# Final residual sum and layer norm: every tile pair summed on TensorE over eight PSUM banks, with GpSimd statistics finished two pairs at a time

A Trainium2 kernel in raw Bass, reviewed for correctness before it was run.

## The reference

~~~python
import numpy as np
import jax
import jax.numpy as jnp
def _softmax(x, axis=-1):
    return jax.nn.softmax(x, axis=axis)
def _gelu(x):
    return jax.nn.gelu(x, approximate=True)
def _silu(x):
    return jax.nn.silu(x)
def _sigmoid(x):
    return jax.nn.sigmoid(x)
def _layernorm(x, axis=-1, eps=1e-05):
    m = jnp.mean(x, axis=axis, keepdims=True)
    v = jnp.var(x, axis=axis, keepdims=True)
    return (x - m) / jnp.sqrt(v + eps)
def _scatter_add(tgt, idx, src, axis=0):
    return tgt.at[idx].add(src)
def _segment_sum(src, seg, n):
    return jax.ops.segment_sum(src, seg, n)
kernel_name = 'mk_gnn_resnorm_d2_gnn_r8_ed14ac'
def setup_inputs(seed: int=0):
    np.random.seed(seed)
    _w = jnp.asarray
    def _rec_inputs():
        import jax
        import jax.numpy as jnp
        _gk = jax.random.key(seed)
        x = -0.0003713 + 1 * jax.random.normal(jax.random.fold_in(_gk, 1), (6250, 256), jnp.float32)
        _s = jax.random.randint(jax.random.fold_in(_gk, 2), (50000,), 0, 6250, jnp.int32)
        _d = jax.random.randint(jax.random.fold_in(_gk, 3), (50000,), 0, 6250, jnp.int32)
        _loop = jnp.arange(6250, dtype=jnp.int32)
        src = jnp.concatenate([_s, _d, _loop])
        dst = jnp.concatenate([_d, _s, _loop])
        _o = jnp.argsort(dst, stable=True)
        src = src[_o]
        dst = dst[_o]
        edge_type_8 = jax.random.randint(jax.random.fold_in(_gk, 12), (106250,), 0, 8, jnp.int32)
        return (x, src, dst, edge_type_8)
    x, src, dst, edge_type_8 = _rec_inputs()
    def _L0_gnn_setup():
        import jax, jax.numpy as jnp
        import numpy as np
        N_NODES = 6250
        N_EDGES = 100000
        D_IN = 256
        D_OUT = 256
        key = jax.random.key(seed)
        k1, k2, k3, k4 = jax.random.split(key, 4)
        bound = 1.0 / np.sqrt(D_IN)
        vertex_features = jax.random.normal(k1, (N_NODES, D_IN), dtype=jnp.float32)
        edge_index = jax.random.randint(k2, (2, N_EDGES), 0, N_NODES, dtype=jnp.int32)
        w0 = jax.random.uniform(k3, (D_IN, D_OUT), minval=-bound, maxval=bound, dtype=jnp.float32)
        w1 = jax.random.uniform(k4, (D_IN, D_OUT), minval=-bound, maxval=bound, dtype=jnp.float32)
        return {'vertex_features': vertex_features, 'edge_index': edge_index, 'w0': w0, 'w1': w1}
    _L0_gnn_all = _L0_gnn_setup()
    _L0_gnn_in = {k: v for k, v in _L0_gnn_all.items() if k in ('w0', 'w1')}
    del _L0_gnn_all
    def _L1_gnn_setup():
        import jax, jax.numpy as jnp
        import numpy as np
        N, E, R, H, D = (3750, 37500, 8, 8, 32)
        IN_F = 256
        NEG_SLOPE = 0.2
        key = jax.random.key(seed)
        k = jax.random.split(key, 6)
        x = jax.random.normal(k[0], (N, IN_F), dtype=jnp.float32)
        W = jax.random.normal(k[1], (R, H * D, IN_F), dtype=jnp.float32) * 0.05
        attn_src = jax.random.normal(k[2], (H, D), dtype=jnp.float32) * 0.1
        attn_dst = jax.random.normal(k[3], (H, D), dtype=jnp.float32) * 0.1
        edge_index = jax.random.randint(k[4], (2, E), 0, N, dtype=jnp.int64) if jax.config.read('jax_enable_x64') else jax.random.randint(k[4], (2, E), 0, N, dtype=jnp.int32)
        edge_type = jax.random.randint(k[5], (E,), 0, R, dtype=edge_index.dtype)
        return dict(x=x, W=W, attn_src=attn_src, attn_dst=attn_dst, edge_index=edge_index, edge_type=edge_type)
    _L1_gnn_all = _L1_gnn_setup()
    _L1_gnn_in = {k: v for k, v in _L1_gnn_all.items() if k in ('W', 'attn_src', 'attn_dst')}
    del _L1_gnn_all
    return {'x': x, 'src': src, 'dst': dst, 'edge_type_8': edge_type_8, 'L0_gnn_w0': _L0_gnn_in['w0'], 'L0_gnn_w1': _L0_gnn_in['w1'], 'L1_gnn_W': _L1_gnn_in['W'], 'L1_gnn_attn_src': _L1_gnn_in['attn_src'], 'L1_gnn_attn_dst': _L1_gnn_in['attn_dst']}
def reference(x, src, dst, edge_type_8, L0_gnn_w0, L0_gnn_w1, L1_gnn_W, L1_gnn_attn_src, L1_gnn_attn_dst):
    import jax
    import jax.numpy as jnp
    def _L0_gnn_ref(vertex_features, edge_index, w0, w1):
        import jax, jax.numpy as jnp
        import numpy as np
        N_NODES = 6250
        N_EDGES = 100000
        D_IN = 256
        D_OUT = 256
        w0_features = vertex_features @ w0
        w1_features = vertex_features @ w1
        dst, src = (edge_index[0], edge_index[1])
        messages = w1_features[src]
        neighbours = jax.ops.segment_sum(messages, dst, num_segments=vertex_features.shape[0])
        return jax.nn.relu(w0_features + neighbours)
    def _L1_gnn_ref(x, W, attn_src, attn_dst, edge_index, edge_type):
        import jax, jax.numpy as jnp
        import numpy as np
        N, E, R, H, D = (3750, 37500, 8, 8, 32)
        IN_F = 256
        NEG_SLOPE = 0.2
        n = x.shape[0]
        r = W.shape[0]
        h, d = attn_src.shape
        h_all = jnp.einsum('nf,rof->rno', x, W).reshape(r, n, h, d)
        src, dst = (edge_index[0], edge_index[1])
        h_src = h_all[edge_type, src]
        h_dst = h_all[edge_type, dst]
        scores = jnp.einsum('ehd,hd->eh', h_src, attn_src) + jnp.einsum('ehd,hd->eh', h_dst, attn_dst)
        scores = jnp.where(scores > 0, scores, NEG_SLOPE * scores)
        amax = jnp.maximum(jax.ops.segment_max(scores, dst, num_segments=n), 0.0)
        w = jnp.exp(scores - amax[dst])
        denom = jax.ops.segment_sum(w, dst, num_segments=n) + 1e-12
        w = w / denom[dst]
        msg = h_src * w[..., None]
        out = jax.ops.segment_sum(msg, dst, num_segments=n)
        return out.reshape(n, h * d)
    edge_index = jnp.stack([src, dst])
    x = _layernorm(x + _L0_gnn_ref(x, edge_index, L0_gnn_w0, L0_gnn_w1), axis=-1)
    x = _layernorm(x + _L1_gnn_ref(x, L1_gnn_W, L1_gnn_attn_src, L1_gnn_attn_dst, edge_index, edge_type_8), axis=-1)
    return x
_drawn_inputs = setup_inputs
def setup_inputs(seed=0):
    import zlib
    import numpy as np
    out = dict(_drawn_inputs(seed))
    spreads = {}
    factors = {}
    for name, (base, spread) in spreads.items():
        noise = np.random.default_rng([zlib.crc32(name.encode()), seed]).standard_normal(out[name].shape)
        drawn = base * np.exp(spread * noise) if base else spread * noise
        out[name] = jnp.asarray(drawn.astype(out[name].dtype))
    for name, factor in factors.items():
        out[name] = (out[name] * factor).astype(out[name].dtype)
    return out
~~~

## The kernel before

This version passed the check below.

Parts that the change does not touch are left out, as marked.

~~~python
from contextlib import ExitStack
import concourse.bass as bass
from concourse import mybir
P = 128
F32 = mybir.dt.float32
BF16 = mybir.dt.bfloat16
F16 = mybir.dt.float16
I32 = mybir.dt.int32
ALU = mybir.AluOpType
ACT = mybir.ActivationFunctionType
X = mybir.AxisListType.X
BIG = 1.0e30
NO_NODE = 8191.0
LN_EPS = 1e-5
DEN_EPS = 1e-12
SLOPE = 0.2
def graph_layers(nc, x, xT, src, dst, etype, w0, w1, W, WT, attn_src, attn_dst, out):
    N, D = x.shape
    E = src.shape[0]
    R = W.shape[0]
    H, HD = attn_src.shape
    DC = D // P
    NT = -(-N // P) + 1
    NT += NT % 2
    NP_ = NT * P
    ET = -(-E // P)
    TAIL = E - (ET - 1) * P
    B = P // H
    NB = -(-(ET + NT - 2) // B)
    STEPS = B * NB
    BLK = -(-STEPS // P)
    KP = BLK * P
    FULL = (ET - 1) // P
    REST = (ET - 1) - FULL * P
    RH = R * H
    AW = D + H
    KW = 2 * P + 2
    SLOTS = B + 1
    assert D == H * HD and B * H == P
    BK = NT // 2
    SPAN = 2 * P
    KR = BLK * P
    FULLR = E // KR
    PP = 2
    TBG = PP * BLK
    TB = 2 * TBG
    NBT = -(-(-(-E // KR)) // (2 * PP))
    NG2 = 2 * NBT
    HC = P // 4
    WW = (TBG * P + BK * (2 * HC - 2)) // HC
    NPAIR = -(-BK // 2)
    HIGH = 4096
    SIDES = P // HC
    COLS = -(-((E + BK * (P - 1)) // P) // 8) * 8
    NG = COLS // 4
    RING = 5
    SEL = 3
    OH = COLS // 2
    MASKED = 9
    EARLY = 6
    GOES_AT, Q_AT = 35, 40
    assert WW <= P and COLS <= KR and OH <= 512 and E <= P * KR and NP_ * 512 < 2 ** 24
    assert WW * HC < HIGH and HIGH * HIGH <= 2 ** 24 and KR < HIGH and NPAIR <= 16
    assert OH % 4 == 0 and OH <= 512 and NT - 1 - Q_AT <= NBT // 2 and 2 * NBT * PP <= P
    def dram(name, shape, dt):
        return nc.dram_tensor(name, shape, dt, kind="Internal").ap()
# ... lines 67 to 77 left out
    with ExitStack() as ctx:
        def sb(name, shape, dt):
            return ctx.enter_context(nc.sbuf_tensor(name, shape, dt))
        def sem(name):
            return ctx.enter_context(nc.semaphore(name))
        nodes = sb("nodes", [P, NT * AW], F32)
        RW = 25600
        region = sb("region", [P, RW], F32)
        ZW = 4864 + NT * RH
        edge_z = sb("edge_z", [P, ZW], F32)
        type_t = sb("type_t", [P, KP], F32)
        local_t = sb("local_t", [P, KP], F32)
        idx_t = sb("idx_t", [P, KP], I32)
        ident = sb("ident", [P, P], F32)
        iota_row = sb("iota_row", [P, P], F32)
        iota_n = sb("iota_n", [P, SPAN], F32)
        pick = sb("pick", [P, H * SLOTS], F32)
        ones = sb("ones", [P, 1], F32)
        part = sb("part", [P, 1], F32)
        minus_half = sb("minus_half", [P, 2], F32)
        iota8 = sb("iota8", [P, R], F32)
        tile_row = sb("tile_row", [1, KP], I32)
        bucket_row = sb("bucket_row", [1, KR], I32)
        wab = sb("wab", [P, DC, 2 * RH], F32)
        job_row = sb("job_row", [1, 32], I32)
        ps = ctx.enter_context(nc.psum_tensor("ps", [P, 8, 512], F32))
        def view(base, at, *shape):
            n = 1
            for s in shape:
                n *= s
            v = base[:, at:at + n]
            names = "abcd"[:len(shape)]
            if len(shape) > 1:
# ... lines 111 to 142 left out
        GA = o
# ... lines 144 to 146 left out
        assert WW * BK <= 3 * KR
        def view16(base, at, *shape):
            n = 1
            for d in shape:
# ... lines 151 to 238 left out
        w_nat = [w_first[:, r, :, :] for r in range(R - 2)] + w_last
        assert (R - 2) * DC * D <= NT * RH and DC * D <= KP
        stats = [sb(f"stats{h}", [P, 6], F32) for h in range(2)]
        moments = [sb(f"moments{h}", [P, 2, 2], F32) for h in range(2)]
        veps = [sb(f"veps{h}", [P, 2], F32) for h in range(2)]
        rstd = [sb(f"rstd{h}", [P, 2], F32) for h in range(2)]
        acc = view(nodes, 0, NT * AW)
        o = 0
# ... lines 247 to 274 left out
        fm = view(edge_z, o, H); o += H
        x1_back = [view(edge_z, o + 2 * D * h, 2, D) for h in range(2)] + \
                  [view(edge_z, 4864 + 2 * D * h, 2, D) for h in range(6)]; o += 4 * D
        assert 12 * D <= NT * RH
        assert o <= 4864
        o = 0
        den = view(region, o, NT, H); o += NT * H
        rden = view(region, o, NT, H); o += NT * H
        res = [view(region, o + 2 * D * h, 2, D) for h in range(8)]; o += 16 * D
        fin = [view(region, o + D * h, D) for h in range(8)]; o += 8 * D
        minus_mean = [view(region, o + 2 * h, 2) for h in range(4)]; o += 8
        shift = [view(region, o + 2 * h, 2) for h in range(4)]; o += 8
        moments_at = [view(region, o + 4 * h, 2, 2) for h in range(4)]; o += 16
        veps_at = [view(region, o + 2 * h, 2) for h in range(4)]; o += 8
        rstd_at = [view(region, o + 2 * h, 2) for h in range(4)]; o += 8
        names = """pads_set edges_in acol_in w_in iotas setup sort_ps sort_in y_ps y_done y_kept bt_made masked counted v_made
            goes_made cells_made scans summed wp_made split_made grids_made at_made at_filled win_v win_a moved halves_made s_near s_made
            o_ps y_ready segs0 sel0_near sel0_made added0 pool_turns rows_stored firsts_made step_rows steps_stored
            tables_ps tables_out local_out lasts_io near_kept firsts_io kl_kept links_io links_made wT_in relu_made
            stats_made stats_seen aggr_made veps_made rstd_made xn_made xt_ps xts_made unit_made unit_copied h_stored jobs_made
            begun mask_made st_near st_made b_made prod_made bsel_made z_made zl_made turned sloped run_made
            hm_made lev_ps lev_in swept picked_made fore_made drop_made carry_kept peaked shifted factors fm_made fm_ps
            scaled exps w_turned w_ready aparts sel_made acc_zero msgs segs added den_made rden_made res_made sum_made
            x2_ps fin_made""".split()
        (pads_set, edges_in, acol_in, w_in, iotas, setup, sort_ps, sort_in, y_ps, y_done, y_kept, bt_made, masked,
         counted, v_made, goes_made, cells_made, scans, summed, wp_made, split_made, grids_made, at_made, at_filled, win_v, win_a, moved,
         halves_made, s_near, s_made, o_ps, y_ready, segs0, sel0_near, sel0_made, added0, pool_turns, rows_stored,
         firsts_made, step_rows, steps_stored, tables_ps, tables_out, local_out, lasts_io, near_kept, firsts_io,
         kl_kept, links_io, links_made, wT_in, relu_made, stats_made, stats_seen, aggr_made, veps_made, rstd_made,
         xn_made, xt_ps, xts_made, unit_made, unit_copied, h_stored, jobs_made, begun, mask_made, st_near, st_made,
         b_made, prod_made, bsel_made, z_made, zl_made, turned, sloped, run_made, hm_made, lev_ps, lev_in, swept,
         picked_made, fore_made, drop_made, carry_kept, peaked, shifted, factors, fm_made, fm_ps, scaled, exps,
         w_turned, w_ready, aparts, sel_made, acc_zero, msgs, segs, added, den_made, rden_made, res_made, sum_made,
         x2_ps, fin_made) = [sem(n) for n in names]
        xt_in = [sem(f"xt_in{h}") for h in range(2)]
        y_stored = [sem(f"y_stored{h}") for h in range(2)]
        x1_kept = [sem(f"x1_kept{h}") for h in range(2)]
        near_in = [sem(f"near_in{h}") for h in range(2)]
        kl_in = [sem(f"kl_in{h}") for h in range(2)]
        links_in = [sem(f"links_in{h}") for h in range(2)]
        x1_in = [sem(f"x1_in{h}") for h in range(8)]
        stored = [sem(f"stored{h}") for h in range(4)]
        gath0 = [sem(f"gath_first{s}") for s in range(RING)]
# ... lines 318 to 320 left out
        ITN = NT // 2
        assert NT % 2 == 0
        SU = {}
        PS = {"counts": 1, "v": 2, "goes": 3, "q": 4, "bucket": 5, "wab": 6}
        IN = {"v": 2, "goes": 3, "q": 5, "w_f": 6, "bucket": 8, "cells": 8, "wab": 11}
# ... lines 326 to 338 left out
        def y_tile_at(k):
            return Q_AT + k // 2 + 1 if k % 2 and Q_AT + k // 2 + 1 < NT else None
        def window_ready(eng, k):
            if on_scalar(k):
                eng.wait_ge(win_a, k // 4 + 1)
            else:
                eng.wait_ge(win_v, k - k // 4)
        AT = {"pads": 0, "wab": 1, "rows": 3, "firsts": 4, "tiles": 5, "gather": 19, "local": 22, "turn": 22, "edges": 26,
              "borders": 31, "whole": 36, "links": 43}
        USED = (E + BK * (P - 1)) // P
        NU = 10 * (BK - 1) + 6
        def done_at(t):
            return -(-(min(t + 1, BK - 1) * USED // (BK - 1)) // 4) - 1
        def turn_at(t):
            return done_at(t) + (9 if t < BK - 1 else 13)
        LATE = 25
        assert all(done_at(t) < NG for t in range(BK)) and done_at(BK - 2) == NG - 1
        def unit_at(t, k):
            return done_at(t) + (10 if t < BK - 1 else 19) + 9 * k // 10
# ... lines 358 to 360 left out
        def _(v):
# ... lines 362 to 367 left out
            v.memset(dst_i, 0).then_inc(pads_set, 1)
            v.memset(minus_half[:, :], -0.5).then_inc(pads_set, 1)
            v.wait_ge(iotas, 2)
            do(v.tensor_copy(iota_row[:, :], it_i[:, 0:P]))
# ... lines 372 to 517 left out
            def values_of(k):
                v.wait_ge(at_made, k + 1)
                if k >= 3:
                    v.wait_ge(moved, k - 2)
                v.tensor_tensor(at[k % 3][:, 0, :, :, :], same[k % 2], rows_of(v_high, k, HC), ALU.mult).then_inc(at_filled, 1)
                v.tensor_tensor(at[k % 3][:, 1, :, :, :], same[k % 2], rows_of(v_low, k, HC), ALU.mult).then_inc(at_filled, 1)
            def windows_of(k):
                if k >= 4:
# ... lines 526 to 651 left out
            def link_rows():
                NBX = KP // B
# ... lines 654 to 671 left out
            def node_sums(t, at_bucket):
                par = t % 2
                x1 = tmp[par]
                v.wait_ge(xt_in[par], 16 * (t // 2 + 1 + (ITN + 1 - par) // 2))
                v.wait_ge(added0, 4 * done_at(t) + 4)
                if t >= 2:
# ... lines 678 to 681 left out
                for h in range(2):
                    v.bn_stats(stats[h][:, :], x1[:, h, :]).then_inc(stats_made, 1)
                for h in range(2):
                    v.wait_ge(stats_made, 2 * t + h + 1)
                    v.sem_inc(stats_seen, 1)
                    v.bn_aggr(moments[par][:, h, :], stats[h][:, :]).then_inc(aggr_made, 1)
                v.wait_ge(aggr_made, 2 * t + 2)
                v.tensor_scalar(veps[par][:, :], moments[par][:, :, 1], LN_EPS, None, ALU.add).then_inc(veps_made, 1)
            def normalise(t):
                par = t % 2
                v.wait_ge(rstd_made, t + 1)
                if t >= 2:
                    v.wait_ge(xt_ps, t - 1)
                    v.wait_ge(x1_kept[par], 16 * (t // 2))
                for h in range(2):
                    v.tensor_scalar(xn[par][:, h, :], tmp[par][:, h, :], moments[par][:, h, 0:1],
                                    rstd[par][:, h:h + 1], ALU.subtract, ALU.mult).then_inc(xn_made, 1)
            pad_rows()
            v.wait_ge(jobs_made, 1)
# ... lines 701 to 703 left out
            for g in range(NG + LATE):
                if g < NG:
                    if g % 4 == 0:
                        some = min(16, COLS - 4 * g)
                        v.load(bucket_regs[0:some], bucket_row[0:1, 4 * g:4 * g + some])
                        bucket = [v.snap(r, min_val=0, max_val=BK - 1) for r in bucket_regs[0:some]]
# ... lines 710 to 716 left out
                if g == AT["local"]:
                    step_places()
                if AT["turn"] < g <= AT["turn"] + 2 * BLK and (g - AT["turn"]) % 2 == 0:
                    turned_places((g - AT["turn"]) // 2 - 1)
                if g == AT["edges"]:
# ... lines 722 to 728 left out
                for t in range(BK):
                    if g == done_at(t) + 1:
                        node_sums(t, jobs[t])
                    if g == done_at(t) + 8:
                        normalise(t)
            v.memset(acc, 0.0).then_inc(acc_zero, 1)
            v.wait_ge(h_stored, 16 * (NT - 1))
            for h in range(2):
                v.wait_ge(x1_kept[h], 16 * ((ITN + 1 - h) // 2))
            v.memset(back, 0.0)
            v.memset(lev, 0.0).then_inc(begun, 1)
            v.wait_ge(begun, 1)
            v.wait_ge(acc_zero, 1)
            v.sem_inc(peaked, 2)
            v.sem_inc(added, 4)
            v.sem_inc(carry_kept, 1)
            v.sem_inc(sum_made, 2)
            def mask(b):
                v.tensor_tensor(tmask[b % 2], type_t[:, ds(B * b, B)].unsqueeze(2).to_broadcast([P, B, R]),
                                iota8[:, :].unsqueeze(1).to_broadcast([P, B, R]), ALU.is_equal).then_inc(mask_made, 1)
            def select(b, half):
                v.wait_ge(mask_made, b + 1)
                v.wait_ge(b_made, 4 * b + 2 * half + 2)
                if b + half:
                    v.wait_ge(bsel_made, 2 * b + half)
                v.tensor_tensor(prod, ps[:, 5 + half, :].rearrange("p (u h r) -> p u h r", u=8, h=H),
# ... lines 755 to 762 left out
            def weigh(b, q):
                s = b % 4
                if q == 0:
                    v.wait_ge(w_turned, b + 1)
                v.tensor_tensor(rows[s][:, 4 * q:4 * q + 4, 0:D].rearrange("p u (h d) -> p u h d", h=H),
                                rows[s][:, 4 * q:4 * q + 4, 0:D].rearrange("p u (h d) -> p u h d", h=H),
                                w_turn[:, 4 * q:4 * q + 4, :].unsqueeze(3).to_broadcast([P, 4, H, HD]),
                                ALU.mult).then_inc(msgs, 1)
            def add_sum(b, q, u, tile):
                at = B * b + 4 * q + u
                v.wait_ge(segs, at + 65)
                v.wait_ge(added, at + 4)
                if q == 0 and u == 0:
                    v.wait_ge(scaled, 2 * b + 2)
                v.tensor_tensor(acc[:, ds(tile * AW, AW)], ps[:, u, 0:AW], acc[:, ds(tile * AW, AW)],
                                ALU.add).then_inc(added, 1)
            def rescale(b, tile):
                v.wait_ge(fm_ps, b + 1)
                v.wait_ge(segs, B * b + 65)
                v.wait_ge(added, B * b + 4)
                by = ps[:, 0, AW:AW + H]
                sums_at = acc[:, ds(tile * AW, D)].rearrange("p (h d) -> p h d", h=H)
                den_at = acc[:, ds(tile * AW + D, H)]
                v.scalar_tensor_tensor(out=sums_at, in0=by.unsqueeze(2).to_broadcast([P, H, HD]), scalar=1.0,
                                       in1=sums_at, op0=ALU.add, op1=ALU.mult).then_inc(scaled, 1)
                v.scalar_tensor_tensor(out=den_at, in0=by, scalar=1.0, in1=den_at,
                                       op0=ALU.add, op1=ALU.mult).then_inc(scaled, 1)
            tile_regs = [v.alloc_register(f"sum_tile{k}") for k in range(B)]
            def tiles_of(b, half):
# ... lines 792 to 795 left out
            def batch(i):
# ... lines 797 to 836 left out
                if a:
                    weigh(i - 1, 0)
                    v.tensor_copy(rows[(i - 1) % 4][:, :, D:AW], w_turn).then_inc(w_ready, 1)
                if o:
                    add_sum(i - 2, 3, 2, old[6])
# ... lines 842 to 908 left out
                    v.tensor_tensor(s_row[h], scores, peak, ALU.subtract).then_inc(shifted, 1)
            in_batches(batch)
            v.wait_ge(added, STEPS + 4)
            every = acc.rearrange("p (t n) -> p t n", n=AW)
            v.tensor_scalar(den, every[:, :, D:AW], DEN_EPS, None, ALU.add).then_inc(den_made, 1)
            v.wait_ge(den_made, 1)
            v.reciprocal(rden, den).then_inc(rden_made, 1)
            v.wait_ge(rden_made, 1)
            def mean_values(it):
                if it >= 8 and it % 2 == 0:
                    v.wait_ge(x2_ps, it // 2 - 3)
                elif it >= 8:
                    v.wait_ge(fin_made, 2 * it - 14)
                v.tensor_tensor(res[it % 8].rearrange("p t (h d) -> p t h d", h=H),
                                every[:, 2 * it:2 * it + 2, 0:D].rearrange("p t (h d) -> p t h d", h=H),
                                rden[:, 2 * it:2 * it + 2, :].unsqueeze(3).to_broadcast([P, 2, H, HD]),
                                ALU.mult).then_inc(res_made, 1)
            def add_first(it):
                v.wait_ge(res_made, it + 1)
                v.wait_ge(x1_in[it % 8], 16 * (it // 8 + 1))
                v.tensor_tensor(res[it % 8], res[it % 8], x1_back[it % 8], ALU.add).then_inc(sum_made, 1)
            def residual_stats(it):
                par = it % 2
                if par:
                    v.wait_ge(sum_made, it // 2 + 3)
                else:
                    v.wait_ge(x2_ps, it // 2 + 1)
                v.wait_ge(aggr_made, 2 * (ITN + it))
                for h in range(2):
                    v.bn_stats(stats[h][:, :], res[it % 8][:, h, :] if par else ps[:, it // 2 % 4, h * D:(h + 1) * D]).then_inc(stats_made, 1)
                if it >= 4:
                    v.wait_ge(rstd_made, ITN + 4 * (it - 4) + 4)
                for h in range(2):
                    v.wait_ge(stats_made, 2 * (ITN + it) + h + 1)
                    v.sem_inc(stats_seen, 1)
                    v.bn_aggr(moments_at[it % 4][:, h, :], stats[h][:, :]).then_inc(aggr_made, 1)
            mean_values(0)
            mean_values(1)
            for it in range(ITN):
                if it + 2 < ITN:
                    mean_values(it + 2)
                if it + 1 < ITN and it % 2 == 0:
                    add_first(it + 1)
                residual_stats(it)
        @block.sync
        def _(sp):
            for a, w in enumerate((w1, w0)):
                sp.dma_start(w01[:, :, a * D:(a + 1) * D], w.rearrange("(c p) n -> p c n", p=P)).then_inc(w_in, 16)
            def load_chunk(it):
                if it >= 2:
                    sp.wait_ge(y_ps, 2 * (it - 1))
                some = min(2 * P, N - 2 * it * P)
                sp.dma_start(x_t[it % 2][:, :, 0:some], xT[:, 2 * it * P:2 * it * P + some]
                             .rearrange("(c p) n -> p c n", p=P)).then_inc(xt_in[it % 2], 16)
# ... lines 963 to 972 left out
            for a, att in enumerate((attn_src, attn_dst)):
                sp.dma_start(acol[:, a, :], att.rearrange("h d -> (h d)").rearrange("(c p) -> p c", p=P),
                             allow_slow_non_contiguous=True).then_inc(acol_in, 16)
            for it in range(ITN):
                if it == 3:
                    sp.dma_start(w_first, W[0:R - 2].rearrange("r (c p) f -> p r c f", p=P)).then_inc(w_in, 16)
                    for n in range(2):
                        sp.dma_start(w_last[n], W[R - 2 + n].rearrange("(c p) f -> p c f", p=P)).then_inc(w_in, 16)
                if it + 2 < ITN:
                    load_chunk(it + 2)
                sp.wait_ge(y_kept, 2 * it + 2)
# ... lines 984 to 1050 left out
            def keep_nodes(t):
                par = t % 2
                sp.wait_ge(xn_made, 2 * t + 2)
                sp.dma_start(x1_d[ds(jobs[t] * (2 * P), 2 * P), :].rearrange("(t p) n -> p t n", p=P),
                             xn[par]).then_inc(x1_kept[par], 16)
            assert BK == ITN and (2 * ITN - 1) * P > N - P and N <= (2 * ITN - 1) * P
            for c in range(NG + LATE):
                if c == AT["rows"]:
# ... lines 1059 to 1065 left out
                if c == AT["whole"]:
                    store_links()
                if AT["whole"] < c <= AT["whole"] + 2 * H and (c - AT["whole"]) % 2 == 0:
                    store_kl((c - AT["whole"]) // 2 - 1)
                if c == AT["links"]:
# ... lines 1071 to 1090 left out
                load_places(b + 2, par)
            load_places(0, 0)
            load_places(1, 1)
            in_pairs(sp, 0, NB - 2, load_ahead)
            load_steps(NB - 2, (NB - 2) % 2)
            load_steps(NB - 1, (NB - 1) % 2)
            def load_x1(it):
                if 2 <= it < 8:
                    sp.wait_ge(b_made, 4 * NB)
                elif it >= 8 and it % 2 == 0:
                    sp.wait_ge(x2_ps, it // 2 - 3)
                elif it >= 8:
                    sp.wait_ge(sum_made, it // 2 - 1)
                sp.dma_start(x1_back[it % 8], x1_d[ds(2 * it * P, 2 * P), :]
                             .rearrange("(t p) n -> p t n", p=P)).then_inc(x1_in[it % 8], 16)
            def store_out(it):
                for h in range(2):
                    sp.wait_ge(fin_made, 2 * it + h + 1)
                    sp.dma_start(out[ds((2 * it + h) * P, P), :], fin[2 * (it % 4) + h]).then_inc(stored[it % 4], 16)
            for it in range(7):
                load_x1(it)
            for it in range(7, ITN):
                load_x1(it)
                store_out(it - 7)
            for it in range(ITN - 7, ITN - 1):
                store_out(it)
            sp.wait_ge(fin_made, NT - 1)
            sp.dma_start(out[(NT - 2) * P:N, :], fin[2 * ((ITN - 1) % 4)][0:N - (NT - 2) * P, :]).then_inc(stored[(ITN - 1) % 4], 16)
            for n in range(4):
                sp.wait_ge(stored[n], 32 * ((ITN + 2 - n) // 4) + (16 if n == (ITN - 1) % 4 else 0))
        @block.gpsimd
        def _(g):
# ... lines 1123 to 1142 left out
            g.tensor_tensor(jumps, jumps, wd[:, 1, :].unsqueeze(1).to_broadcast([P, WW, BK]), ALU.mult).then_inc(goes_made, 1)
            for h in range(2):
                g.wait_ge(y_stored[h], 16 * ((ITN + 1 - h) // 2))
            g.wait_ge(y_ready, 1)
            def inverse_deviation(t):
                par = t % 2
                g.wait_ge(veps_made, t + 1)
                if t >= 2:
                    g.wait_ge(xn_made, 2 * t - 2)
                g.tensor_tensor(rstd[par][:, :], veps[par][:, :], minus_half[:, :], ALU.pow).then_inc(rstd_made, 1)
            for c in range(NG + LATE):
                if c < NG:
                    if 4 * c <= OH < 4 * c + 4:
                        g.wait_ge(y_ready, 2)
                    gather_columns(c)
                if c == AT["gather"]:
                    gather_step_rows()
                for t in range(BK):
                    if c == done_at(t) + 7:
# ... lines 1162 to 1164 left out
            def gather(b, s):
                for q in range(4):
                    g.wait_ge(segs, B * b + 4 * q + 4)
                    g.sem_inc(pool_turns, 1)
                    for u in range(4):
                        k = 4 * q + u
                        g.indirect_dma_start(rows[s][:, k, :], None, ha_rows,
                                             bass.IndirectOffsetOnAxis(ap=idx_t[:, B * b + k:B * b + k + 1], axis=0),
                                             bounds_check=row_bound, oob_is_err=True).then_inc(gath[s][q], 16)
            g.wait_ge(begun, 1)
            for b in range(NB):
                gather(b, b % 4)
            def finish(it):
                n = it % 4
                g.wait_ge(aggr_made, 2 * (ITN + it) + 2)
                if it >= 4:
                    g.wait_ge(fin_made, 2 * it - 6)
                g.tensor_scalar(veps_at[n], moments_at[n][:, :, 1], LN_EPS, None, ALU.add).then_inc(rstd_made, 1)
                g.tensor_scalar(minus_mean[n], moments_at[n][:, :, 0], -1.0, None, ALU.mult).then_inc(rstd_made, 1)
                g.wait_ge(rstd_made, ITN + 4 * it + 1)
                g.tensor_tensor(rstd_at[n], veps_at[n], minus_half[:, :], ALU.pow).then_inc(rstd_made, 1)
                g.wait_ge(rstd_made, ITN + 4 * it + 3)
                g.tensor_tensor(shift[n], minus_mean[n], rstd_at[n], ALU.mult).then_inc(rstd_made, 1)
            for it in range(ITN):
                finish(it)
        @block.scalar
        def _(a):
            def by_blocks(row):
                return row.rearrange("p (t b) -> p b t", b=BLK)
            def keep_products(tile):
                par, h = tile // 2 % 2, tile % 2
                a.wait_ge(y_ps, tile + 1)
                if tile >= 4 and h == 0:
                    a.wait_ge(y_stored[par], 16 * ((tile // 2 - 2) // 2 + 1))
                a.copy(y_two[par][:, h, :], ps[:, tile % 2, 0:D]).then_inc(y_kept, 1)
# ... lines 1200 to 1216 left out
            a.wait_ge(sort_ps, PS["v"])
            for n, blocks in enumerate((slice(0, 4), slice(4, BLK))):
                a.copy(by_blocks(v_col)[:, blocks, :],
                       ps[:, 4 + n, 0:(blocks.stop - blocks.start) * P].rearrange("p (b t) -> p b t", t=P)).then_inc(sort_in, 1)
# ... lines 1221 to 1227 left out
            a.wait_ge(sort_ps, PS["q"])
            for n, blocks in enumerate((slice(0, 4), slice(4, BLK))):
                a.activation(by_blocks(q_i)[:, blocks, :],
                             ps[:, 6 + n, 0:(blocks.stop - blocks.start) * P].rearrange("p (b t) -> p b t", t=P),
# ... lines 1232 to 1235 left out
            def windows_of(k, first, end):
                if k >= 4 and first == 0:
                    a.wait_ge(moved, k - 3)
                to = win[k % 4]
# ... lines 1240 to 1288 left out
            LONE = 2 * min(t for t in range(BK) if unit_at(t, 0) >= NG) - 1
# ... lines 1290 to 1292 left out
            def copy_unit(t, n, h, q):
# ... lines 1294 to 1297 left out
                if q < 4:
# ... lines 1299 to 1302 left out
                    a.copy(own[:, 2 * q:2 * q + 2, 0:D],
                           ps[:, bank, :].rearrange("p (r n) -> p r n", r=2)).then_inc(unit_copied, 1)
                elif 2 * t + h < NT - 1:
                    a.copy(b_sb[:, ds(jobs[t] * (2 * RH) + h * RH, RH)], ps[:, bank, RH:2 * RH])
                    a.copy(own[:, :, D:AW],
                           ps[:, bank, 0:RH].rearrange("p (r n) -> p r n", r=R)).then_inc(unit_copied, 1)
                    a.wait_ge(unit_copied, n + 1)
                    if tile > LONE:
# ... lines 1311 to 1313 left out
                else:
                    a.copy(b_sb[:, ds(jobs[t] * (2 * RH) + h * RH, RH)], ps[:, bank, RH:2 * RH]).then_inc(unit_copied, 1)
            unit = 0
            for c in range(NG + LATE + 1):
# ... lines 1318 to 1341 left out
            def distances(b, q):
                for u in range(4):
                    last = a.activation(apart[q % 2][:, u, :], iota_row[:, :], ACT.Abs,
                                        bias=local_t[:, ds(B * b + 4 * q + u, 1)], scale=-1.0)
                last.then_inc(aparts, 1)
            def one_hots(b, q):
                a.wait_ge(aparts, 4 * b + q + 1)
                a.wait_ge(segs, B * b + 4 * q + 52)
                a.activation(sel[q].rearrange("p u e -> p (u e)"), apart[q % 2].rearrange("p u e -> p (u e)"), ACT.Relu,
                             bias=ones[:, 0:1], scale=-1.0).then_inc(sel_made, 1)
            def batch(i):
                h = i % 2
# ... lines 1354 to 1373 left out
                if summing:
                    one_hots(i - 1, 3)
                if c:
                    a.wait_ge(drop_made, 2 * i + 2)
                    a.activation(factor, drop, ACT.Exp).then_inc(factors, 1)
                    a.wait_ge(shifted, i + 1)
                    a.activation(e_row, s_row[h], ACT.Exp).then_inc(exps, 1)
            in_batches(batch)
            def normalise(it):
                par = it % 2
                a.wait_ge(rstd_made, ITN + 4 * it + 4)
                if it >= 4:
                    a.wait_ge(stored[it % 4], 32 * (it // 4))
                for h in range(2):
                    a.activation(fin[2 * (it % 4) + h], res[it % 8][:, h, :] if par else ps[:, it // 2 % 4, h * D:(h + 1) * D],
                                 ACT.Identity, bias=shift[it % 4][:, h:h + 1], scale=rstd_at[it % 4][:, h:h + 1]).then_inc(fin_made, 1)
            for it in range(ITN):
                normalise(it)
        @block.tensor
        def _(t):
            def turn_rows(row, bank):
                for b in range(BLK):
                    mm = t.transpose(ps[:, bank + b // 4, (b % 4) * P:(b % 4) * P + P], row[:, b * P:b * P + P], ident[:, :])
                return mm
            t.wait_ge(w_in, 32)
# ... lines 1399 to 1425 left out
            def move(k):
                t.wait_ge(at_filled, 2 * k + 2)
                window_ready(t, k)
                if k >= 2:
                    t.wait_ge(halves_made, k - 1)
                else:
                    t.wait_ge(sort_in, IN["v"])
                for j in range(TB):
                    mm = t.matmul(ps[0:WW, 2 + k % 2, j // TBG * 2 * HC:j // TBG * 2 * HC + 2 * HC],
                                  lhsT=win[k % 4][:, j, :] if on_scalar(k) else win[k % 4][:, j // 2, :, j % 2],
                                  rhs=at[k % 3][:, :, j // 2, :, j % 2],
                                  start=(j % TBG == 0), stop=(j % TBG == TBG - 1))
                mm.then_inc(moved, 1)
# ... lines 1439 to 1563 left out
            def factor_rows(b):
                t.wait_ge(fm_made, b + 1)
                t.wait_ge(sel_made, 4 * b + 1)
                t.wait_ge(added, B * b + 1)
                t.matmul(ps[:, 0, AW:AW + H], lhsT=sel[0][:, 0, :], rhs=fm, start=True, stop=True).then_inc(fm_ps, 1)
            def sum_edges(b, q):
                if q == 0:
                    t.wait_ge(w_ready, b + 1)
                t.wait_ge(msgs, 4 * b + q + 1)
                t.wait_ge(sel_made, 4 * b + q + 1)
                for u in range(4):
                    t.wait_ge(added, B * b + 4 * q + u + 1)
                    t.matmul(ps[:, u, 0:AW], lhsT=sel[q][:, u, :], rhs=rows[b % 4][:, 4 * q + u, :],
                             start=True, stop=True).then_inc(segs, 1)
            halves_at = {}
            def batch(i):
# ... lines 1580 to 1583 left out
                if a:
                    t.wait_ge(exps, i)
                    if i >= 2:
                        t.wait_ge(msgs, 4 * i - 4)
                    t.transpose(ps[:, 4, 0:P], e_row, ident[:, :]).then_inc(w_turned, 1)
                if c:
                    t.wait_ge(zl_made, i + 1)
# ... lines 1591 to 1610 left out
                if ahead:
                    destination_scores(i + 2, 1)
                if a:
                    sum_edges(i - 1, 2)
                if ahead:
                    halves_at[i + 2, 1] = tiles_of(i + 2, 1)
            in_batches(batch)
            t.wait_ge(added, STEPS + 4)
            def residual_sums(it):
                bank = it // 2 % 4
                if it >= 8:
                    t.wait_ge(fin_made, 2 * (it - 8) + 2)
                t.wait_ge(x1_in[it % 8], 16 * (it // 8 + 1))
                t.matmul(ps[:, bank, :], lhsT=ident[:, :], rhs=x1_back[it % 8].rearrange("p t n -> p (t n)"), start=True, stop=False)
                t.wait_ge(res_made, it + 1)
                t.matmul(ps[:, bank, :], lhsT=ident[:, :], rhs=res[it % 8].rearrange("p t n -> p (t n)"),
                         start=False, stop=True).then_inc(x2_ps, 1)
            for it in range(0, ITN, 2):
                residual_sums(it)
def kernel(x, src, dst, edge_type_8, L0_gnn_w0, L0_gnn_w1, L1_gnn_W, L1_gnn_attn_src, L1_gnn_attn_dst):
    import numpy as np
    import concourse.bacc as bacc
    from concourse.bass_utils import run_bass_kernel_spmd
    x, W = np.asarray(x), np.asarray(L1_gnn_W)
    n, d = x.shape
    r = W.shape[0]
    arrays = {
# ... lines 1638 to 1644 left out
    aps = {k: nc.dram_tensor(k + "_in", a.shape, mybir.dt.from_np(a.dtype), kind="ExternalInput").ap()
           for k, a in arrays.items()}
    out = nc.dram_tensor("out", (n, d), F32, kind="ExternalOutput").ap()
# ... lines 1648 to 1651 left out
~~~

## The change

The last phase divides the aggregated messages by the softmax denominator, adds the first layer's output and normalises each row. Before, only even tile pairs were summed by identity matmuls into PSUM, and odd pairs were added on VectorE. Now every pair goes through TensorE, rotating over all eight PSUM banks, which removes `add_first` and `sum_made`. GpSimd computes the inverse deviation and shift for two pairs per call, which halves the number of its small instructions.

~~~diff
--- before.py
+++ after.py
@@ -93,9 +93,9 @@
         iota_n = sb("iota_n", [P, SPAN], F32)
         pick = sb("pick", [P, H * SLOTS], F32)
         ones = sb("ones", [P, 1], F32)
         part = sb("part", [P, 1], F32)
-        minus_half = sb("minus_half", [P, 2], F32)
+        minus_half = sb("minus_half", [P, 4], F32)
         iota8 = sb("iota8", [P, R], F32)
         tile_row = sb("tile_row", [1, KP], I32)
         bucket_row = sb("bucket_row", [1, KR], I32)
         wab = sb("wab", [P, DC, 2 * RH], F32)
@@ -281,21 +281,24 @@
         den = view(region, o, NT, H); o += NT * H
         rden = view(region, o, NT, H); o += NT * H
         res = [view(region, o + 2 * D * h, 2, D) for h in range(8)]; o += 16 * D
         fin = [view(region, o + D * h, D) for h in range(8)]; o += 8 * D
-        minus_mean = [view(region, o + 2 * h, 2) for h in range(4)]; o += 8
-        shift = [view(region, o + 2 * h, 2) for h in range(4)]; o += 8
-        moments_at = [view(region, o + 4 * h, 2, 2) for h in range(4)]; o += 16
-        veps_at = [view(region, o + 2 * h, 2) for h in range(4)]; o += 8
-        rstd_at = [view(region, o + 2 * h, 2) for h in range(4)]; o += 8
+        minus_mean = view(region, o, 8); o += 8
+        shifts = view(region, o, 8); o += 8
+        shift = [shifts[:, 2 * h:2 * h + 2] for h in range(4)]
+        moments_all = view(region, o, 8, 2); o += 16
+        moments_at = [moments_all[:, 2 * h:2 * h + 2, :] for h in range(4)]
+        veps_all = view(region, o, 8); o += 8
+        rstd_all = view(region, o, 8); o += 8
+        rstd_at = [rstd_all[:, 2 * h:2 * h + 2] for h in range(4)]
         names = """pads_set edges_in acol_in w_in iotas setup sort_ps sort_in y_ps y_done y_kept bt_made masked counted v_made
             goes_made cells_made scans summed wp_made split_made grids_made at_made at_filled win_v win_a moved halves_made s_near s_made
             o_ps y_ready segs0 sel0_near sel0_made added0 pool_turns rows_stored firsts_made step_rows steps_stored
             tables_ps tables_out local_out lasts_io near_kept firsts_io kl_kept links_io links_made wT_in relu_made
             stats_made stats_seen aggr_made veps_made rstd_made xn_made xt_ps xts_made unit_made unit_copied h_stored jobs_made
             begun mask_made st_near st_made b_made prod_made bsel_made z_made zl_made turned sloped run_made
             hm_made lev_ps lev_in swept picked_made fore_made drop_made carry_kept peaked shifted factors fm_made fm_ps
-            scaled exps w_turned w_ready aparts sel_made acc_zero msgs segs added den_made rden_made res_made sum_made
+            scaled exps w_turned w_ready aparts sel_made acc_zero msgs segs added den_made rden_made res_made
             x2_ps fin_made""".split()
         (pads_set, edges_in, acol_in, w_in, iotas, setup, sort_ps, sort_in, y_ps, y_done, y_kept, bt_made, masked,
          counted, v_made, goes_made, cells_made, scans, summed, wp_made, split_made, grids_made, at_made, at_filled, win_v, win_a, moved,
          halves_made, s_near, s_made, o_ps, y_ready, segs0, sel0_near, sel0_made, added0, pool_turns, rows_stored,
@@ -303,9 +306,9 @@
          kl_kept, links_io, links_made, wT_in, relu_made, stats_made, stats_seen, aggr_made, veps_made, rstd_made,
          xn_made, xt_ps, xts_made, unit_made, unit_copied, h_stored, jobs_made, begun, mask_made, st_near, st_made,
          b_made, prod_made, bsel_made, z_made, zl_made, turned, sloped, run_made, hm_made, lev_ps, lev_in, swept,
          picked_made, fore_made, drop_made, carry_kept, peaked, shifted, factors, fm_made, fm_ps, scaled, exps,
-         w_turned, w_ready, aparts, sel_made, acc_zero, msgs, segs, added, den_made, rden_made, res_made, sum_made,
+         w_turned, w_ready, aparts, sel_made, acc_zero, msgs, segs, added, den_made, rden_made, res_made,
          x2_ps, fin_made) = [sem(n) for n in names]
         xt_in = [sem(f"xt_in{h}") for h in range(2)]
         y_stored = [sem(f"y_stored{h}") for h in range(2)]
         x1_kept = [sem(f"x1_kept{h}") for h in range(2)]
@@ -741,9 +744,8 @@
             v.wait_ge(acc_zero, 1)
             v.sem_inc(peaked, 2)
             v.sem_inc(added, 4)
             v.sem_inc(carry_kept, 1)
-            v.sem_inc(sum_made, 2)
             def mask(b):
                 v.tensor_tensor(tmask[b % 2], type_t[:, ds(B * b, B)].unsqueeze(2).to_broadcast([P, B, R]),
                                 iota8[:, :].unsqueeze(1).to_broadcast([P, B, R]), ALU.is_equal).then_inc(mask_made, 1)
             def select(b, half):
@@ -914,42 +916,30 @@
             v.wait_ge(den_made, 1)
             v.reciprocal(rden, den).then_inc(rden_made, 1)
             v.wait_ge(rden_made, 1)
             def mean_values(it):
-                if it >= 8 and it % 2 == 0:
-                    v.wait_ge(x2_ps, it // 2 - 3)
-                elif it >= 8:
-                    v.wait_ge(fin_made, 2 * it - 14)
+                if it >= 8:
+                    v.wait_ge(x2_ps, it - 7)
                 v.tensor_tensor(res[it % 8].rearrange("p t (h d) -> p t h d", h=H),
                                 every[:, 2 * it:2 * it + 2, 0:D].rearrange("p t (h d) -> p t h d", h=H),
                                 rden[:, 2 * it:2 * it + 2, :].unsqueeze(3).to_broadcast([P, 2, H, HD]),
                                 ALU.mult).then_inc(res_made, 1)
-            def add_first(it):
-                v.wait_ge(res_made, it + 1)
-                v.wait_ge(x1_in[it % 8], 16 * (it // 8 + 1))
-                v.tensor_tensor(res[it % 8], res[it % 8], x1_back[it % 8], ALU.add).then_inc(sum_made, 1)
             def residual_stats(it):
-                par = it % 2
-                if par:
-                    v.wait_ge(sum_made, it // 2 + 3)
-                else:
-                    v.wait_ge(x2_ps, it // 2 + 1)
+                v.wait_ge(x2_ps, it + 1)
                 v.wait_ge(aggr_made, 2 * (ITN + it))
                 for h in range(2):
-                    v.bn_stats(stats[h][:, :], res[it % 8][:, h, :] if par else ps[:, it // 2 % 4, h * D:(h + 1) * D]).then_inc(stats_made, 1)
+                    v.bn_stats(stats[h][:, :], ps[:, it % 8, h * D:(h + 1) * D]).then_inc(stats_made, 1)
                 if it >= 4:
-                    v.wait_ge(rstd_made, ITN + 4 * (it - 4) + 4)
+                    v.wait_ge(rstd_made, ITN + 4 * ((it - 4) // 2) + 4)
                 for h in range(2):
                     v.wait_ge(stats_made, 2 * (ITN + it) + h + 1)
                     v.sem_inc(stats_seen, 1)
                     v.bn_aggr(moments_at[it % 4][:, h, :], stats[h][:, :]).then_inc(aggr_made, 1)
-            mean_values(0)
-            mean_values(1)
+            for it in range(4):
+                mean_values(it)
             for it in range(ITN):
-                if it + 2 < ITN:
-                    mean_values(it + 2)
-                if it + 1 < ITN and it % 2 == 0:
-                    add_first(it + 1)
+                if it + 4 < ITN:
+                    mean_values(it + 4)
                 residual_stats(it)
         @block.sync
         def _(sp):
             for a, w in enumerate((w1, w0)):
@@ -1096,12 +1086,10 @@
             load_steps(NB - 1, (NB - 1) % 2)
             def load_x1(it):
                 if 2 <= it < 8:
                     sp.wait_ge(b_made, 4 * NB)
-                elif it >= 8 and it % 2 == 0:
-                    sp.wait_ge(x2_ps, it // 2 - 3)
                 elif it >= 8:
-                    sp.wait_ge(sum_made, it // 2 - 1)
+                    sp.wait_ge(x2_ps, it - 7)
                 sp.dma_start(x1_back[it % 8], x1_d[ds(2 * it * P, 2 * P), :]
                              .rearrange("(t p) n -> p t n", p=P)).then_inc(x1_in[it % 8], 16)
             def store_out(it):
                 for h in range(2):
@@ -1148,9 +1136,9 @@
                 par = t % 2
                 g.wait_ge(veps_made, t + 1)
                 if t >= 2:
                     g.wait_ge(xn_made, 2 * t - 2)
-                g.tensor_tensor(rstd[par][:, :], veps[par][:, :], minus_half[:, :], ALU.pow).then_inc(rstd_made, 1)
+                g.tensor_tensor(rstd[par][:, :], veps[par][:, :], minus_half[:, 0:2], ALU.pow).then_inc(rstd_made, 1)
             for c in range(NG + LATE):
                 if c < NG:
                     if 4 * c <= OH < 4 * c + 4:
                         g.wait_ge(y_ready, 2)
@@ -1173,21 +1161,22 @@
                                              bounds_check=row_bound, oob_is_err=True).then_inc(gath[s][q], 16)
             g.wait_ge(begun, 1)
             for b in range(NB):
                 gather(b, b % 4)
-            def finish(it):
-                n = it % 4
-                g.wait_ge(aggr_made, 2 * (ITN + it) + 2)
-                if it >= 4:
-                    g.wait_ge(fin_made, 2 * it - 6)
-                g.tensor_scalar(veps_at[n], moments_at[n][:, :, 1], LN_EPS, None, ALU.add).then_inc(rstd_made, 1)
-                g.tensor_scalar(minus_mean[n], moments_at[n][:, :, 0], -1.0, None, ALU.mult).then_inc(rstd_made, 1)
-                g.wait_ge(rstd_made, ITN + 4 * it + 1)
-                g.tensor_tensor(rstd_at[n], veps_at[n], minus_half[:, :], ALU.pow).then_inc(rstd_made, 1)
-                g.wait_ge(rstd_made, ITN + 4 * it + 3)
-                g.tensor_tensor(shift[n], minus_mean[n], rstd_at[n], ALU.mult).then_inc(rstd_made, 1)
-            for it in range(ITN):
-                finish(it)
+            def finish(j):
+                its = min(2, ITN - 2 * j)
+                at = slice(4 * (j % 2), 4 * (j % 2) + 2 * its)
+                g.wait_ge(aggr_made, 2 * (ITN + 2 * j + its))
+                if j >= 2:
+                    g.wait_ge(fin_made, 4 * j - 4)
+                g.tensor_scalar(veps_all[:, at], moments_all[:, at, 1], LN_EPS, None, ALU.add).then_inc(rstd_made, 1)
+                g.tensor_scalar(minus_mean[:, at], moments_all[:, at, 0], -1.0, None, ALU.mult).then_inc(rstd_made, 1)
+                g.wait_ge(rstd_made, ITN + 4 * j + 1)
+                g.tensor_tensor(rstd_all[:, at], veps_all[:, at], minus_half[:, 0:2 * its], ALU.pow).then_inc(rstd_made, 1)
+                g.wait_ge(rstd_made, ITN + 4 * j + 3)
+                g.tensor_tensor(shifts[:, at], minus_mean[:, at], rstd_all[:, at], ALU.mult).then_inc(rstd_made, 1)
+            for j in range(-(-ITN // 2)):
+                finish(j)
         @block.scalar
         def _(a):
             def by_blocks(row):
                 return row.rearrange("p (t b) -> p b t", b=BLK)
@@ -1379,14 +1368,13 @@
                     a.wait_ge(shifted, i + 1)
                     a.activation(e_row, s_row[h], ACT.Exp).then_inc(exps, 1)
             in_batches(batch)
             def normalise(it):
-                par = it % 2
-                a.wait_ge(rstd_made, ITN + 4 * it + 4)
+                a.wait_ge(rstd_made, ITN + 4 * (it // 2) + 4)
                 if it >= 4:
                     a.wait_ge(stored[it % 4], 32 * (it // 4))
                 for h in range(2):
-                    a.activation(fin[2 * (it % 4) + h], res[it % 8][:, h, :] if par else ps[:, it // 2 % 4, h * D:(h + 1) * D],
+                    a.activation(fin[2 * (it % 4) + h], ps[:, it % 8, h * D:(h + 1) * D],
                                  ACT.Identity, bias=shift[it % 4][:, h:h + 1], scale=rstd_at[it % 4][:, h:h + 1]).then_inc(fin_made, 1)
             for it in range(ITN):
                 normalise(it)
         @block.tensor
@@ -1616,17 +1604,17 @@
                     halves_at[i + 2, 1] = tiles_of(i + 2, 1)
             in_batches(batch)
             t.wait_ge(added, STEPS + 4)
             def residual_sums(it):
-                bank = it // 2 % 4
+                bank = it % 8
                 if it >= 8:
                     t.wait_ge(fin_made, 2 * (it - 8) + 2)
                 t.wait_ge(x1_in[it % 8], 16 * (it // 8 + 1))
                 t.matmul(ps[:, bank, :], lhsT=ident[:, :], rhs=x1_back[it % 8].rearrange("p t n -> p (t n)"), start=True, stop=False)
                 t.wait_ge(res_made, it + 1)
                 t.matmul(ps[:, bank, :], lhsT=ident[:, :], rhs=res[it % 8].rearrange("p t n -> p (t n)"),
                          start=False, stop=True).then_inc(x2_ps, 1)
-            for it in range(0, ITN, 2):
+            for it in range(ITN):
                 residual_sums(it)
 def kernel(x, src, dst, edge_type_8, L0_gnn_w0, L0_gnn_w1, L1_gnn_W, L1_gnn_attn_src, L1_gnn_attn_dst):
     import numpy as np
     import concourse.bacc as bacc
~~~

## The check

The check is the build for the chip, then a run in the instruction-level simulator with its race detector on. The run must end, and the outputs must be finite and agree with the reference within bounds. The ways it can end:

A. it passes
B. a data race: two accesses to the same memory (SBUF, PSUM or DRAM) that nothing orders, a PSUM bank conflict among them
C. a semaphore race: a wait that different increments can meet, or an increment or clear that is not ordered with a wait and can change what the wait sees
D. deadlock or hang: instructions wait on each other for ever, whether the build finds the cycle, the simulator stops, or the run times out
E. NaN or inf turns up in an output or on the way
F. wrong values: finite, but they differ from the reference by more than the check allows
G. a read of memory that was never written or still holds another tile's data, or an access out of bounds
H. the build refuses the kernel: no space, an operand or instruction that the hardware rules do not allow, or a check of the builder such as low-precision accumulation
I. the chip stops the program with an error

## The review, before the run

Sizes: N = 6250 gives NT = 50 and ITN = BK = 25. B = 16, NB = 55 and STEPS = 880.

**PSUM banks 4–7 are new in this phase and deserve the least trust.** The batch phase used them for transposed weights (bank 4), destination scores (`ps[:, 5 + half, :]`) and, in parts not shown, probably the level and turn products. The only gate before `residual_sums(0)` is `t.wait_ge(added, STEPS + 4)`.
- VectorE's reads of these banks precede its last `add_sum` in its in-order stream, so `added` covers them.
- Where these banks are concerned, ScalarE's reads for batch i come before `exps`, if there are any. TensorE waits for `exps` before turning the weights, and sums only after that.
- TensorE has also waited on `msgs` and `w_ready` for the last batch.

No reader of banks 4–7 appears to be left outside this chain.

**Bank reuse.** `residual_sums(it)` waits `fin_made >= 2 * (it - 8) + 2`, so `normalise(it - 8)` has read the bank. That followed `rstd_made`, then `aggr_made`, then `bn_stats`, so VectorE's read is also ordered. ScalarE reads a bank only after VectorE has finished with it.

**res.** The only reader is now TensorE. `mean_values(k)` waits `x2_ps >= k - 7`, which is exactly `residual_sums(k - 8)` complete. The loop produces k = 0..3 and then `it + 4` up to 24, so there are 25 increments of `res_made`.

**x1_back.** The only reader is TensorE, and `load_x1` waits `x2_ps >= it - 7`. TensorE waited on `x1_in` before that matmul, so two loads never share a semaphore in flight. For it = 24 the wait is 64, and loads 0, 8, 16 and 24 give 64. The `b_made` gate on the aliased slots is unchanged.

**Batched statistics.** `finish(j)` covers pairs 2j and 2j+1, which are columns `4 * (j % 2)` onward. That matches `shift`, `rstd_at` and `moments_at` indexed by `it % 4`.
- `aggr_made` starts at 50. `finish(12)` has its = 1 and waits for 100, the exact total.
- `rstd_made` starts at 25 and gains 4 for each of 13 calls. `normalise(24)` waits for 25 + 48 + 4 = 77, the exact total.
- Moments reuse: `residual_stats(it)` waits for all four increments of `finish((it - 4) // 2)`. For it = 4 and 5 that is j = 0, which read both pairs.
- Shift and rstd reuse: `finish(j)` waits `fin_made >= 4j - 4`, so `normalise(2j - 3)` is complete. At j = 12 this is 44, which is 2 · 22.
- `minus_mean` and `veps_all` of j - 2 were read on GpSimd before the waits of `finish(j - 1)`.

**stats.** Each `bn_stats` still waits for the earlier `aggr_made` count, and each `bn_aggr` waits for its `stats_made`.

**Deadlock.** `normalise(it)` now needs statistics up to pair it + 1.
- SP reaches `store_out(i)` after loading pair i + 7, so the partner pair is already loaded.
- Apart from its own operands (`x1_in` and `res_made`), `residual_sums(it)` needs only `normalise(it - 8)`, whose partner is it - 7 at the latest.
- `residual_stats(it)` needs `finish((it - 4) // 2)`, whose aggregates and earlier outputs are older.
- `normalise(it)` needs the store of it - 4, which SP reaches after a load that waits only on `x2_ps >= it - 4`.

No wait closes a cycle.

**Layouts and build.** Offsets in `region` are the same total. The matmul operands flatten contiguous [2, D] views, and a 512-column fp32 output fills one bank. `minus_half` grows by 8 bytes, is fully memset, and the older user is sliced to `0:2`. `sum_made` is removed from both lists and all its visible uses. SBUF is fairly full, which leaves a small risk of space.

**Numerics.** Odd pairs now take the fp32 identity path that even pairs already passed. An identity matmul would spread a NaN across partitions, but odd pairs hold only full tiles (up to tile 47). Pair 24, with the pad tile, took this path before. Start and stop flags form one closed group per bank.

Chances: A 92%, B 3%, C 1%, D 1%, E 0.5%, F 1%, G 0.5%, H 1%, I 0%.

Forecast: A

## The result

The version passed the check. It also gave the right result on a Trainium2 chip.

## Why

With N = 6250 the constants are NT = 50, ITN = 25, B = 16, NB = 55 and STEPS = 880.

**First use of banks 4 to 7.** The old phase used `bank = it // 2 % 4`; the new one uses `bank = it % 8`, so it enters banks that the batches used. TensorE first passes `t.wait_ge(added, STEPS + 4)`. The head start of 4 and one increment per `add_sum` make 884, so this wait needs the very last sum. VectorE's reads of banks 5 and 6 in `select` stand earlier in its stream. TensorE has also passed `t.wait_ge(w_ready, b + 1)` and the `msgs` wait for the last batch, after its transpose into bank 4. Some readers of these banks are in lines left out. For those, the pass under the race detector is the evidence.

**Bank reuse.** From pair 8 on, `t.wait_ge(fin_made, 2 * (it - 8) + 2)` holds the overwrite until `normalise(it - 8)` has read the same bank. That read waited on `rstd_made`, which waited on `aggr_made`, which follows `bn_stats` on the bank. VectorE and ScalarE therefore do not meet on one bank. Had the old bank formula stayed, pairs 0 and 1 would share bank 0, with no wait between pair 1's first matmul and the readers of pair 0.

**Reuse of `res` and `x1_back`.** Every pair now raises `x2_ps`, so `v.wait_ge(x2_ps, it - 7)` means that `residual_sums(it - 8)` is complete. `load_x1` has the same wait. Taken alone, the old count `it // 2 - 3` would be too low: for it = 10 it asks for 2, while slot 2 is free only at 3. In this code other waits would still have covered that gap: before `mean_values(10)` VectorE has passed the `x2_ps` wait of `residual_stats(5)`, which asks for 6, and before `load_x1(10)` SP has passed the `fin_made` waits of `store_out(2)`.

**Batched statistics.** `finish(j)` waits for `2 * (ITN + 2 * j + its)`. The last call has its = 1 and waits for 100, the exact total: 50 from the first layer and 50 here. `rstd_made` starts this phase at 25 and gains 4 in each of 13 calls, so it ends at 77. `normalise(24)` waits for 25 + 48 + 4 = 77.

Columns `4 * (j % 2)` onward are the slots that `it % 4` selects in `shift`, `rstd_at` and `moments_at`. Overwriting `shift` and `rstd_at` is held by `g.wait_ge(fin_made, 4 * j - 4)`, which means `normalise(2j - 3)` is complete.

**The moments wait.** `residual_stats(it)` waits for `ITN + 4 * ((it - 4) // 2) + 4`. With the old `4 * (it - 4)`, pair 7 would wait for 41, the end of `finish(3)`. In VectorE's code that wait stands before the `bn_aggr` of pair 7. In GpSimd's code `finish(3)` first waits for `aggr_made` 66, which needs that same `bn_aggr`. VectorE and GpSimd would wait for each other for ever.

**No cycle from the batching.** `normalise(it)` now also needs pair it + 1 when `it` is even and is not the last pair. On SP, `store_out(i)` comes after `load_x1(i + 7)`, or after every load for the last seven pairs, so the partner's load is already issued. Besides its own operands (`x1_in` and `res_made`), `residual_sums(it)` waits, from pair 8 on, for the outputs of pair it - 8.

**Numerics.** Even pairs already took the fp32 identity matmul and passed. The pad tile is in pair 24, an even pair. Odd pairs end at tile 47, row 6143, and so hold only real rows.

No run with a part left out is shown. The slips above are worked from the code and were not run. The speed of the change is not shown.

## On a chip

A simulator pass is one run and does not by itself prove that engines never meet on a PSUM bank on hardware; the Trainium skill's page "PSUM — Partial Sum Buffer" says such a meeting raises an error rather than a stall, and can return wrong data. Here a chip run also gave the right result, which agrees with the waits in the code, though how many runs were made is not shown.

## The review in hindsight

The forecast was right. The steps that decided it were the recounts of semaphores whose meaning had changed: `x2_ps` now counts every pair, and `rstd_made` gains four per two pairs. The review carried `rstd_made` and `aggr_made` to their last values, 77 and 100, and checked the short final call with its = 1. It also tested for a cycle caused by the batching, using SP's order of loads and stores.

Two statements were looser than the rest. It called `t.wait_ge(added, STEPS + 4)` "The only gate before `residual_sums(0)`", although `t.wait_ge(x1_in[it % 8], 16 * (it // 8 + 1))` stands before the first matmul too; this makes the order stronger, not weaker. It also stated that "ScalarE's reads for batch i come before `exps`" without quoting a line, and the code shown does not settle that for every reader of banks 4 to 7. Neither touched the conclusion.

## What to carry to other kernels

When a change makes an operation run on every trip instead of every second trip, or groups two trips into one call, every wait on its semaphore needs its count worked out again, including the last odd trip. Batching makes the first consumer depend on a later trip, so check that the producers of that later trip do not wait on the same consumer or on the batch itself. When a phase starts to use PSUM banks that an earlier phase used, find the wait that covers each old reader.
